# A change to a kernel

A Trainium2 kernel in raw Bass. Each change is traced through the code before it is run; then its result is given, and at the end why.

## The inputs

From the reference program:

~~~python
kernel_name = 'mk_gnn_resnorm_d1_gnn_r8_0f5931'
_drawn_inputs = setup_inputs
def setup_inputs(seed: int=0):
    np.random.seed(seed)
    _w = jnp.asarray
    def _rec_inputs():
        import jax
        import jax.numpy as jnp
        _gk = jax.random.key(seed)
        x = -0.0003713 + 1 * jax.random.normal(jax.random.fold_in(_gk, 1), (6250, 256), jnp.float32)
        src = jax.random.randint(jax.random.fold_in(_gk, 2), (200000,), 0, 6250, jnp.int32)
        dst = jnp.minimum((6250 * jax.random.uniform(jax.random.fold_in(_gk, 3), (200000,)) ** 2.0).astype(jnp.int32), 49999)
        _o = jnp.argsort(dst, stable=True)
        src = src[_o]
        dst = dst[_o]
        return (x, src, dst)
    x, src, dst = _rec_inputs()
    def _L0_gnn_setup():
        import jax, jax.numpy as jnp
        import numpy as np
        N = 6250
        E = 100000
        D_IN = 256
        D_H = 512
        D_OUT = 256
        key = jax.random.key(seed)
        ks = jax.random.split(key, 12)
        s = lambda d: 1.0 / np.sqrt(d)
        x = jax.random.normal(ks[0], (N, D_IN), dtype=jnp.float32)
        edge_index = jax.random.randint(ks[1], (2, E), 0, N, dtype=jnp.int64)
        W_rel = jax.random.uniform(ks[2], (D_IN, D_H), jnp.float32, -s(D_IN), s(D_IN))
        b_rel = jax.random.uniform(ks[3], (D_H,), jnp.float32, -s(D_IN), s(D_IN))
        W_root = jax.random.uniform(ks[4], (D_IN, D_H), jnp.float32, -s(D_IN), s(D_IN))
        W_ih = jax.random.uniform(ks[5], (4 * D_H, D_H), jnp.float32, -s(D_H), s(D_H))
        W_hh = jax.random.uniform(ks[6], (4 * D_H, D_H), jnp.float32, -s(D_H), s(D_H))
        b_ih = jax.random.uniform(ks[7], (4 * D_H,), jnp.float32, -s(D_H), s(D_H))
        b_hh = jax.random.uniform(ks[8], (4 * D_H,), jnp.float32, -s(D_H), s(D_H))
        W_fc = jax.random.uniform(ks[9], (D_H, D_OUT), jnp.float32, -s(D_H), s(D_H))
        b_fc = jax.random.uniform(ks[10], (D_OUT,), jnp.float32, -s(D_H), s(D_H))
        return {'x': x, 'edge_index': edge_index, 'W_rel': W_rel, 'b_rel': b_rel, 'W_root': W_root, 'W_ih': W_ih, 'W_hh': W_hh, 'b_ih': b_ih, 'b_hh': b_hh, 'W_fc': W_fc, 'b_fc': b_fc}
    _L0_gnn_all = _L0_gnn_setup()
    _L0_gnn_in = {k: v for k, v in _L0_gnn_all.items() if k in ('W_rel', 'b_rel', 'W_root', 'W_ih', 'W_hh', 'b_ih', 'b_hh', 'W_fc', 'b_fc')}
    del _L0_gnn_all
    return {'x': x, 'src': src, 'dst': dst, 'L0_gnn_W_rel': _L0_gnn_in['W_rel'], 'L0_gnn_b_rel': _L0_gnn_in['b_rel'], 'L0_gnn_W_root': _L0_gnn_in['W_root'], 'L0_gnn_W_ih': _L0_gnn_in['W_ih'], 'L0_gnn_W_hh': _L0_gnn_in['W_hh'], 'L0_gnn_b_ih': _L0_gnn_in['b_ih'], 'L0_gnn_b_hh': _L0_gnn_in['b_hh'], 'L0_gnn_W_fc': _L0_gnn_in['W_fc'], 'L0_gnn_b_fc': _L0_gnn_in['b_fc']}
def setup_inputs(seed=0):
    import zlib
    import numpy as np
    out = dict(_drawn_inputs(seed))
    spreads = {}
    factors = {'L0_gnn_b_rel': 36.09, 'L0_gnn_b_ih': 8.0, 'L0_gnn_b_hh': 8.0}
    for name, (base, spread) in spreads.items():
        noise = np.random.default_rng([zlib.crc32(name.encode()), seed]).standard_normal(out[name].shape)
        drawn = base * np.exp(spread * noise) if base else spread * noise
        out[name] = jnp.asarray(drawn.astype(out[name].dtype))
    for name, factor in factors.items():
        out[name] = (out[name] * factor).astype(out[name].dtype)
    return out
~~~

## The kernel

This version passes the check below. Parts that the changes do not touch are left out, as marked.

~~~python
from contextlib import ExitStack, nullcontext
import concourse.bass as bass
from concourse import mybir
N_NODES, N_EDGES = 6250, 200000
D_IN, D_H, D_OUT = 256, 512, 256
P = 128
TN = 125
GN = 2 * TN
GROUPS = N_NODES // GN
DENSE = 3
FIRST_TILE = 2 * DENSE
TILES = 2 * (GROUPS - DENSE)
WN = 10
SN = 5
GROUP_WINDOWS = GN // WN
WINDOWS = DENSE * GROUP_WINDOWS
SPANS = DENSE * GN // SN
FIRST_SLOTS, SLOTS = (2, 2, 2, 2), (2, 1, 2, 1)
SRC_HI = -(-N_NODES // P)
SCOLS = SN * SRC_HI
WCOLS = WN * SRC_HI
X_BATCH = 7
X_BATCHES = SRC_HI // X_BATCH
CHUNK = P
QC = 4
PQ = QC // 2
CHUNKS = -(-N_EDGES // CHUNK)
STEPS = -(-CHUNKS // QC)
CHUNK_COLS = STEPS * QC + QC
MAX_STEPS = TILES * (STEPS - 1) + 1
MAX_VISITS = TILES * STEPS
MAX_PAIRS = SPANS * STEPS
PAIRS = 4
QP, QPC = 98, 16
RING = 7
IDX_AHEAD = 1
HOTS = 4
D_ROW = 2 * D_IN
HIGH_BITS = -4096
XR = 4
X_WHOLE = N_NODES // P // XR
X_REST = N_NODES - X_WHOLE * XR * P
X_PIECES = X_WHOLE + 1
PARTS = 7
POOL_PIECES = 3
SP_PIECES, ACT_PIECES = (0, 1, 2, 3, 4, 5, 6, 8, 10), (7, 9, 11, 12)
KI, KH = D_IN // P, D_H // P
GATES = 3 * KH
BLOCKS = KH + GATES
BANKS = 3
EPS = 1e-5
T_MORE_A, T_MORE_B, T_STEPS, T_GROUP0, T_SPAN = 0, 64, 128, 129, 160
T_COLS = T_SPAN + SPANS
PACK = 2048
ALL_PARTS = ((0, 0), (0, 1), (1, 0), (1, 1))
TILE_0 = ((0, 0), None, (0, 1), None)
TILE_1 = ((1, 0), None, (1, 1), None)
class Turn:
    def __init__(self, n, group, t=None, parts=ALL_PARTS, w=None, wins=(0, 0, 0, 0), k=None, batches=(), begin=False, end=False):
        self.n, self.group, self.t, self.parts, self.w, self.wins = n, group, t, parts, w, wins
        self.k, self.batches, self.begin, self.end = k, batches, begin, end
def make_turns():
    turns, w, tile_group = [], 0, DENSE
    def tiles(**more):
        begun = turns and turns[-1].t is None
        turns.append(Turn(len(turns), tile_group, t=2 * (tile_group - DENSE), parts=TILE_1 if begun else ALL_PARTS, **more))
    for k in range(DENSE):
        past = (k + 1) * GROUP_WINDOWS
# ... lines 69 to 81 left out
        turns.append(Turn(len(turns), k, parts=TILE_0, k=k))
    turns.append(Turn(len(turns), tile_group, t=2 * (tile_group - DENSE), parts=TILE_1))
    return turns
TURNS = make_turns()
HEAD = len(TURNS)
FIRST = 1 + min(u.n for u in TURNS if u.t is None)
PERIOD = (HEAD - 1 - FIRST) // (DENSE - 1)
PERIOD_TILES = 2 * (PERIOD - 1)
def runs(i, past):
    out = []
    while i < past:
        j = i + 1
        while i >= 2 and TURNS[i].w is not None and j < past and TURNS[j].wins == TURNS[i].wins and TURNS[j].parts == TURNS[i].parts:
            j += 1
        out.append((i, j - i))
        i = j
    return out
FIRST_RUNS, PERIOD_RUNS = runs(0, FIRST), runs(FIRST, FIRST + PERIOD)
def next_tile(i):
    return TURNS[i].t if TURNS[i].t is not None else TURNS[i + 1].t
def gnn_kernel(nc, x, xT, xb, srcT, dstT, dstq, w_rel, w_root, w_ihT, w_fc, b_rel, b_ih, b_hh, b_fc, out):
    f32, f32r, i32, u16 = mybir.dt.float32, mybir.dt.float32r, mybir.dt.int32, mybir.dt.uint16
    bf16, f16 = mybir.dt.bfloat16, mybir.dt.float16
    ALU, ACT, AX = mybir.AluOpType, mybir.ActivationFunctionType, mybir.AxisListType
    ds = bass.ds
    x_parts = nc.dram_tensor("x_parts", (N_NODES, D_ROW), f32, kind="Internal").ap()
    with ExitStack() as ctx:
        def sb(name, shape, dt=f32):
            return ctx.enter_context(nc.sbuf_tensor(name, shape, dt))
        def pb(name, shape, dt=f32):
            return ctx.enter_context(nc.psum_tensor(name, shape, dt))
        def sem(name):
            return ctx.enter_context(nc.semaphore(name))
        iota_f = sb("iota_f", [P, P])
        iota_h = sb("iota_h", [P, SCOLS, 2], f16)
        tile_first = sb("tile_first", [P, TILES])
        span_key = sb("span_key", [P, SPANS])
        ident = sb("ident", [P, P])
        ones = sb("ones", [P, 1])
# ... lines 121 to 129 left out
        onehot = sb("onehot", [P, HOTS * QC, TN + 1], f32r)
# ... lines 131 to 167 left out
        parts = [wih_flat[:, i * size:(i + 1) * size] for i in range(3)] + [cell_flat[:, 0:size], w_sb[:, 0:size]]
        parts += [flat_a[:, 7900 + i * size:7900 + (i + 1) * size] for i in range(2)]
        parts = [piece.rearrange("p (r h d) -> p r h d", r=XR, h=2) for piece in parts]
# ... lines 171 to 175 left out
        def piece(i):
            return rest if i == X_WHOLE else parts[i % PARTS]
        def wait_split(engine, i):
            if i < POOL_PIECES:
                engine.wait_ge(piece_split_pool, i + 1)
            else:
                engine.wait_ge(piece_split_dve, i - POOL_PIECES + 1)
        def piece_source(i):
            return x_rest if i == X_WHOLE else x_body[:, i * XR:(i + 1) * XR, :]
        def piece_target(i):
            return x_parts_rest if i == X_WHOLE else x_parts_body[:, i * XR:(i + 1) * XR, :, :]
        below = flat_a[0:QP, 0:SPANS * QPC]
        counts = flat_a[0:QP, 7400:7400 + 2 * TILES + 2 * SPANS + 1]
        dst_i = hot_key[:, :, :, :, :].rearrange("p s q k c -> p (s q k c)")[:, 0:2 * CHUNK_COLS].bitcast(i32)
        row = flat_a[0:1, 3200:3200 + 10 * 200].rearrange("p (r c) -> p r c", r=10)
        row_i = flat_a[0:1, 6800:6800 + 200].bitcast(i32)
        tile_end = flat_a[:, 5300:5300 + TILES]
        span_first = flat_a[:, 5400:5400 + SPANS]
        span_end = flat_a[:, 5700:5700 + SPANS]
# ... lines 195 to 199 left out
        ps_win = pb("ps_win", [P, 512])
        ps_blk = [pb(f"ps_blk{b}", [P, 512]) for b in range(BANKS)]
        ps_tr = pb("ps_tr", [P, 512])
        ps_y = pb("ps_y", [P, 512])
# ... lines 204 to 209 left out
        piece_split_pool = sem("piece_split_pool")
        piece_split_dve = sem("piece_split_dve")
        raw_high = sem("raw_high")
        piece_out = [sem(f"piece_out{i}") for i in range(PARTS + 1)]
        const_made = sem("const_made")
        setup = sem("setup")
        counts_ready = sem("counts_ready")
        counted = sem("counted")
        table_ready = sem("table_ready")
        gate_bias_ready = sem("gate_bias_ready")
        idx_copied = sem("idx_copied")
        landed = [[sem(f"landed{k}_{j}") for j in range(QC)] for k in range(RING)]
        gathered = sem("gathered")
        steps_summed = sem("steps_summed")
        hot_ready = sem("hot_ready")
        hot_used = sem("hot_used")
# ... lines 226 to 255 left out
        def unpack(engine, regs, at):
            packed, first, past = regs
            engine.reg_load(packed, table[0:1, at:at + 1] if isinstance(at, int) else table[0:1, ds(at, 1)])
            engine.reg_alu(first, packed, PACK, ALU.python_divide)
            engine.reg_alu(past, first, -PACK, ALU.mult)
            engine.reg_add(past, past, packed)
            return engine.snap(first, min_val=0, max_val=CHUNKS - 1), engine.snap(past, min_val=1, max_val=CHUNKS)
        def next_pair(engine, pair, place, more):
            engine.reg_add(pair, pair, 1)
            engine.reg_add(place, place, 1)
            engine.reg_alu(more, place, PAIRS, ALU.is_lt)
            engine.reg_alu(place, place, more, ALU.mult)
        block = ctx.enter_context(nc.Block())
        @block.sync
        def _(sp):
            sp.dma_start(dstq_sb, dstq[0:QP * QPC * CHUNK].rearrange("(p c e) -> p c e", p=QP, c=QPC)).then_inc(dstq_in, 16)
            sp.dma_start(dst_next, dstq[QPC * CHUNK:(QP + 1) * QPC * CHUNK].rearrange("(p e) -> p e", p=QP)[:, 0:CHUNK]).then_inc(dstq_in, 16)
            sp.dma_start(src_sb[:, :], srcT).then_inc(edges_in, 16)
            sp.dma_start(dst_i, dstT).then_inc(edges_in, 16)
            sp.sem_inc(gathered, RING)
            for i in SP_PIECES:
                wait_split(sp, i)
                sp.dma_start(piece_target(i), piece(i)).then_inc(piece_out[i % PARTS], 16)
            for i in range(PARTS + 1):
                sp.wait_ge(piece_out[i], 16 * max(len(range(i, X_WHOLE, PARTS)), 1))
            sp.dma_start(wroot_sb[:, :, :], w_root.rearrange("(k p) n -> p k n", p=P)).then_inc(weights_in, 16)
            sp.dma_start(wrel_sb[:, :, :], w_rel.rearrange("(k p) n -> p k n", p=P)).then_inc(weights_in, 16)
# ... lines 283 to 295 left out
        def _(pool):
# ... lines 297 to 300 left out
            for nodes, base, unit in ((span_first, 0, SN), (span_end, SN, SN), (span_key, 0, SCOLS)):
                g.iota(nodes[:, :], pattern=[[unit, SPANS]], base=base, channel_multiplier=0, **imprecise).then_inc(const_made, 1)
            g.memset(ones[:, :], 1.0).then_inc(const_made, 1)
            g.iota(iota_f[:, :], pattern=[[1, P]], base=0, channel_multiplier=0, **imprecise).then_inc(const_made, 1)
            g.iota(iota_h[:, :, :], pattern=[[1, SCOLS], [0, 2]], base=0, channel_multiplier=0, **imprecise).then_inc(const_made, 1)
# ... lines 306 to 310 left out
            for i in range(POOL_PIECES):
                low = piece(i)[:, :, 1, :]
                pool.wait_ge(piece_high, i + 1)
                g.tensor_tensor(low, low, piece(i)[:, :, 0, :], ALU.subtract).then_inc(piece_split_pool, 1)
            pool.wait_ge(table_ready, 1)
            pool.wait_ge(edges_in, 32)
            steps = pool.value_load(table[0:1, T_STEPS:T_STEPS + 1], min_val=2 * TILES, max_val=MAX_STEPS)
            group0 = pool.value_load(table[0:1, T_GROUP0:T_GROUP0 + 1], min_val=0, max_val=2 * STEPS)
            def chunk_of(s):
                return pool.snap(((s + group0) % STEPS) * QC, min_val=0, max_val=(STEPS - 1) * QC)
            def copy_index(chunk, k, j):
                g.tensor_copy(idx[:, k % RING, j:j + 1], src_sb[:, ds(chunk + j, 1)]).then_inc(idx_copied, 1)
            for k in range(IDX_AHEAD):
                chunk = chunk_of(pool.snap(0 * steps + k))
                for j in range(QC):
                    copy_index(chunk, k, j)
            for k in range(RING):
# ... lines 328 to 330 left out
                if ahead >= RING:
                    for j in range(QC):
                        pool.wait_ge(landed[ahead - RING][j], 16)
                pool.sem_inc(steps_begun, 1)
                for j in range(QC):
# ... lines 336 to 339 left out
            for i in range(PARTS + 1):
                pool.wait_ge(piece_out[i], 16 * max(len(range(i, X_WHOLE, PARTS)), 1))
            with pool.Fori(1, (steps + (RING - 1)) // RING) as r:
                for k in range(RING):
# ... lines 344 to 354 left out
            for k in range(RING):
                for j in range(QC):
                    pool.wait_ge(landed[k][j], ((steps + (RING - 1)) // RING) * 16)
        @block.tensor
        def _(pe):
            mm = nc.tensor.matmul
            pe.sem_inc(steps_summed, RING)
            pe.sem_inc(hot_used, HOTS)
            pe.sem_inc(pairs_summed, PAIRS)
            pe.sem_inc(xs_used, 1)
            pe.wait_ge(const_made, 11)
            pe.wait_ge(counts_ready, 1)
            mm(ps_y[0:1, 0:2 * TILES + 2 * SPANS + 1], ones[0:QP, :], counts, start=True, stop=True).then_inc(counted, 1)
            pe.wait_ge(table_ready, 1)
            step_0 = pe.alloc_register("step_0")
            visit_0 = pe.alloc_register("visit_0")
            pair_0 = pe.alloc_register("pair_0")
            pe_regs = [pe.alloc_register(name) for name in ("packed", "first", "past")]
            place = pe.alloc_register("place")
            more_places = pe.alloc_register("more_places")
            pe.reg_mov(place, 0)
# ... lines 376 to 378 left out
            def marker(o):
                return mm(o[:, 0:1], zero_bf[:, 0:o.shape[0]], zero_bf[:, 0:1], start=False, stop=True)
            def windows(w0, n_windows):
                for i in range(n_windows):
                    w = w0 + i
                    bank = (ps_win, ps_tr)[i % 2]
                    pe.wait_ge(win_evac, w + (2 if i == 0 else 1))
                    mm(bank[:, 0:SCOLS], zero_bf[:, 0:P], zero_bf[:, 0:SCOLS], start=True, stop=False)
                    for side in range(2):
                        at = w * 2 + (T_SPAN + side)
                        o = bank[:, side * SCOLS:(side + 1) * SCOLS]
                        first, past = unpack(pe, pe_regs, at)
                        with pe.Fori(first, past, QC):
                            s = pe.snap(pair_0, min_val=0, max_val=MAX_PAIRS)
                            half = pe.snap(place, min_val=0, max_val=PAIRS - 1)
                            pe.wait_ge(pairs_ready, s + 1)
                            for j in range(QC):
                                last = mm(o, hot_lo[:, ds(half, 1), j // 2, :, j % 2].squeeze(1), hot_key[:, ds(half, 1), j // 2, :, j % 2].squeeze(1), start=False, stop=False)
                            last.then_inc(pairs_summed, 1)
                            next_pair(pe, pair_0, place, more_places)
                    marker(bank[:, 0:WCOLS]).then_inc(win_done, 1)
            product = ps_win[:, 0:KI * GN]
            def product_begin(k):
                pe.wait_ge(win_evac, k * GROUP_WINDOWS + (GROUP_WINDOWS + 2))
            def product_batch(k, i):
                pe.wait_ge(xs_in, (k * X_BATCHES + i) * 16 + 16)
                for b in range(X_BATCH):
                    for c in range(KI):
                        last = mm(ps_win[:, c * GN:(c + 1) * GN], xs[:, b, c * P:(c + 1) * P], adj[:, i * X_BATCH + b, :],
                                  start=(i == 0 and b == 0 and c == 0), stop=False)
                last.then_inc(xs_used, 1)
            def product_end():
                marker(product).then_inc(tr_done, 1)
            def visit(o, s, u, hot, first=False):
                slot = pe.snap((s % RING) * QC, min_val=0, max_val=(RING - 1) * QC)
                pe.wait_ge(gathered, s + (RING + 1))
                pe.wait_ge(hot_ready, u + 1)
                for j in range(QC):
                    ins = mm(o, onehot[:, hot * QC + j, 0:TN], rows[:, ds(slot + j, 1), :].squeeze(1), start=(first and j == 0), stop=False)
                    if j == 0 and not first:
                        ins.then_inc(steps_summed, 1)
                ins.then_inc(hot_used, 1)
            def part_sum(t, a, part):
                o = ps_agg[a][0:TN, :]
                col = (T_MORE_A, T_MORE_B)[part] + a
# ... lines 424 to 440 left out
            def transposes(t):
                pe.wait_ge(agg_evac, t + 4)
                for a in range(2):
                    for k in range(KI):
                        c = k * GN + a * TN
                        tr = nc.tensor.transpose(ps_tr[:, c:c + TN], agg_n[:, a, k * P:(k + 1) * P], ident[0:TN, 0:TN])
                tr.then_inc(tr_done, 1)
            def hidden_root(n, m):
                if m == 0:
                    pe.wait_ge(weights_in, 16 * 5)
                    pe.wait_ge(xt_in, n * 16 + 16)
                if m < BANKS:
                    pe.wait_ge(gate_done, n * GATES + (GATES - BANKS + m + 1))
                else:
                    pe.wait_ge(relu_done, n * KH + (m - BANKS + 1))
                for k in range(KI):
                    mm(ps_blk[m % BANKS][:, 0:GN], wroot_sb[:, k, m * P:(m + 1) * P], x_t[:, k, :], start=(k == 0), stop=False)
            def hidden_rel(n, m):
                pe.wait_ge(tr_evac, n + 1)
                for k in range(KI):
                    last = mm(ps_blk[m % BANKS][:, 0:GN], wrel_sb[:, k, m * P:(m + 1) * P], agg_t[:, k, :], start=False, stop=(k == KI - 1))
                last.then_inc(blk_ready, 1)
            def gates(n, j):
                if j == 0:
                    pe.wait_ge(relu_done, n * KH + KH)
                for which in range(3):
                    b = 3 * j + which
                    if b >= BANKS:
                        pe.wait_ge(gate_done, n * GATES + (GATES + b - BANKS + 1))
                    o = ps_blk[b % BANKS][:, 0:GN]
                    col = which * D_H + j * P
                    for k in range(KH):
                        last = mm(o, wih_sb[:, k, col:col + P], h_t[:, k, :], start=(k == 0), stop=(k == KH - 1))
                    last.then_inc(blk_ready, 1)
            def last_layer(n):
                pe.wait_ge(y_sum, n + 1)
                for k in range(KH):
                    pe.wait_ge(h2_done, n * KH + (k + 1))
                    for a in range(2):
                        last = mm(ps_y[0:TN, a * D_OUT:(a + 1) * D_OUT], sig_o[:, k, a * TN:(a + 1) * TN],
                                  wfc_sb[:, k, :], start=(k == 0 and a == 0), stop=(k == KH - 1 and a == 1))
                last.then_inc(y_ready, 1)
            def turn(n, t=None, parts=ALL_PARTS, first=False, dense=False, w=None, wins=(0, 0, 0, 0), k=None, batches=()):
                for j in range(KH):
                    if parts[j] is not None:
                        part_sum(t, *parts[j])
                    if not first:
                        gates(n - 1, j)
                    if wins[j] > 0:
                        windows(w, wins[j])
                        w = w + wins[j]
                    if j < len(batches):
                        product_batch(k, batches[j])
                hidden_root(n, 0)
                hidden_root(n, 1)
                if not first:
                    last_layer(n - 1)
                if w is not None:
                    pe.wait_ge(win_evac, w + 2)
                if not dense:
                    transposes(t)
                hidden_root(n, 2)
                for m in range(BANKS):
                    hidden_rel(n, m)
                hidden_root(n, 3)
                hidden_rel(n, 3)
            def turns(run, period=None):
                i, count = run
                u = TURNS[i]
                n, t, w, k = u.n, next_tile(i), u.w, u.k
                if period is not None:
                    n, t = period * PERIOD + n, period * PERIOD_TILES + t
                    w = None if w is None else period * GROUP_WINDOWS + w
                    k = None if k is None else pe.snap(period + k, min_val=0, max_val=DENSE - 1)
                if u.begin:
                    product_begin(k)
                if u.t is None:
                    product_end()
                if count == 1:
                    turn(n, t=t, parts=u.parts, first=(i == 0), dense=u.t is None, w=w, wins=u.wins, k=k, batches=u.batches)
                else:
                    with pe.Fori(0, count) as r:
                        turn(r + n, t=r * 2 + t, w=r * sum(u.wins) + w, wins=u.wins)
# ... lines 524 to 537 left out
        def _(act):
# ... lines 539 to 551 left out
            def load_xt(n, g):
                if not (isinstance(n, int) and n == 0):
                    act.wait_ge(blk_ready, n * BLOCKS - (BLOCKS - KH))
                act.dma_start(x_t[:, :, :], xT_v[ds(g, 1), :, :, :].squeeze(0)).then_inc(xt_in, 16)
            def load_xn(n, g):
                act.wait_ge(y_sum, n + 1)
                act.dma_start(x_n[:, :, :], x_v[ds(g, 1), :, :, :].squeeze(0)).then_inc(xn_in, 16)
            def load_batch(k, i):
                act.wait_ge(xs_used, k * X_BATCHES + (i + 1))
                act.dma_start(xs, xb_v[:, i * X_BATCH:(i + 1) * X_BATCH, :]).then_inc(xs_in, 16)
            def windows(w0, n_windows, first_node):
                for i in range(n_windows):
                    act.wait_ge(win_done, w0 + (i + 1))
                    c = first_node + i * WN
                    nc.scalar.activation(adj[:, :, c:c + WN].rearrange("p k d -> p d k"),
                                         (ps_win, ps_tr)[i % 2][:, 0:WCOLS].rearrange("p (d k) -> p d k", d=WN), ACT.Copy).then_inc(win_evac, 1)
            def copy_low(t, a):
                act.wait_ge(agg_done, t + (a + 1))
                nc.scalar.activation(agg_n[:, a, :], ps_agg[a][0:TN, D_IN:D_ROW], ACT.Copy).then_inc(low_copied, 1)
            def sums_t(n, ps):
                act.wait_ge(tr_done, n + 1)
                nc.scalar.activation(agg_t[:, :, :].rearrange("p k n -> p (k n)"), ps[:, 0:KI * GN], ACT.Copy).then_inc(tr_evac, 1)
            def relu(n):
                for m in range(KH):
                    act.wait_ge(blk_ready, n * BLOCKS + (m + 1))
                    nc.scalar.activation(h_t[:, m, :], ps_blk[m % BANKS][:, 0:GN], ACT.Relu, bias=brel_sb[:, m:m + 1]).then_inc(relu_done, 1)
            def tanh_cell(n, j):
                act.wait_ge(cell_done, n * KH + (j + 1))
                nc.scalar.activation(sig_i[:, j, :], tanh_g[:, j, :], ACT.Tanh).then_inc(tanh_c_done, 1)
            def gates(n, j):
                for which, (dst, bias, fn) in enumerate(((sig_i, bias_i, ACT.Sigmoid), (tanh_g, bias_g, ACT.Tanh),
                                                         (sig_o, bias_o, ACT.Sigmoid))):
                    b = 3 * j + which
                    act.wait_ge(blk_ready, n * BLOCKS + (KH + b + 1))
                    nc.scalar.activation(dst[:, j, :], ps_blk[b % BANKS][:, 0:GN], fn,
                                         bias=bg_sb[:, bias + j:bias + j + 1]).then_inc(gate_done, 1)
            def cell_tanhs(n, j):
                if j >= 1:
                    tanh_cell(n, j - 1)
                if j == KH - 1:
                    tanh_cell(n, j)
            def deviation(n):
                act.wait_ge(var_ready, n + 1)
                nc.scalar.activation(std[:, :], ve[:, :], ACT.Sqrt).then_inc(std_ready, 1)
            def store(n, g):
                act.wait_ge(out_ready, n + 1)
                act.dma_start(out_v[ds(g, 1), :, :, :].squeeze(0), y[:, :, :]).then_inc(y_free, 16)
            def turn(n, g, g1=None, g2=None, t=None, parts=ALL_PARTS, dense=False, w=None, wins=(0, 0, 0, 0), node=0, k=None, batches=()):
                if g2 is not None:
                    deviation(n - 2)
                load_xt(n, g)
                if batches:
                    load_batch(k, batches[0])
                if g1 is not None:
                    load_xn(n - 1, g1)
                for j in range(KH):
                    if parts[j] is not None and parts[j][1] == 1:
                        copy_low(t, parts[j][0])
                    if g1 is not None:
                        gates(n - 1, j)
                    if wins[j] > 0:
                        windows(w, wins[j], node)
                        w = w + wins[j]
                        node += wins[j] * WN
                    if g1 is not None:
                        cell_tanhs(n - 1, j)
                    if j + 1 < len(batches):
                        load_batch(k, batches[j + 1])
                    if j == 1 and g2 is not None:
                        store(n - 2, g2)
                sums_t(n, ps_win if dense else ps_tr)
                relu(n)
# ... lines 624 to 629 left out
            for i in range(PARTS + 1):
                act.wait_ge(piece_out[i], 16 * max(len(range(i, X_WHOLE, PARTS)), 1))
            act.wait_ge(gate_bias_ready, 1)
            order = [u.group for u in TURNS] + list(range(HEAD, GROUPS))
# ... lines 634 to 653 left out
        def _(dve):
# ... lines 655 to 658 left out
            def link(ins):
                n_setup[0] += 1
                ins.then_inc(setup, 1)
                dve.wait_ge(setup, n_setup[0])
            def high_part(i):
                dve.wait_ge(piece_in[i], 16)
                v.tensor_scalar(piece(i)[:, :, 0, :].bitcast(i32), piece(i)[:, :, 1, :].bitcast(i32),
                                HIGH_BITS, None, ALU.bitwise_and).then_inc(piece_high, 1)
            def low_part(i):
                low = piece(i)[:, :, 1, :]
                dve.wait_ge(piece_high, i + 1)
                v.tensor_tensor(low, low, piece(i)[:, :, 0, :], ALU.subtract).then_inc(piece_split_dve, 1)
            def split_pieces(first, past):
                high_part(first)
                for i in range(first, past):
                    if i + 1 < past:
                        high_part(i + 1)
                    low_part(i)
            def split_gathered(k):
                at, raw_top = ds(k * QC, QC), raw_tops[k % 2]
                for j in range(QC):
                    dve.wait_ge(landed[k][j], 16)
                if k >= 2:
                    dve.wait_ge(gathered, RING + k - 1)
                v.tensor_scalar(raw_top.bitcast(i32), rows_f[:, at, D_IN:D_ROW].bitcast(i32), HIGH_BITS, None, ALU.bitwise_and).then_inc(raw_high, 1)
                dve.wait_ge(raw_high, k + 1)
                v.tensor_copy(rows[:, at, 0:D_IN], raw_top)
                v.tensor_tensor(rows[:, at, D_IN:D_ROW], rows_f[:, at, D_IN:D_ROW], raw_top, ALU.subtract).then_inc(gathered, 1)
            link(v.memset(row[:, :, :], 0.0))
            link(v.memset(table[:, :], 0))
            dve.wait_ge(dstq_in, 32)
            v.tensor_reduce(chunk_stat[:, 0, 0:QPC], dstq_sb, AX.X, ALU.max).then_inc(setup, 1)
            v.tensor_reduce(chunk_stat[:, 1, 0:QPC], dstq_sb, AX.X, ALU.min).then_inc(setup, 1)
            v.tensor_reduce(chunk_stat[:, 1, QPC:QPC + 1], dst_next, AX.X, ALU.min).then_inc(setup, 1)
            n_setup[0] += 3
            dve.wait_ge(setup, n_setup[0])
            dve.wait_ge(const_made, 6)
            high_part(0)
            high_part(1)
            col = 0
            for n_ranges, bounds in ((TILES, (tile_first[0:QP, :], tile_end[0:QP, :])),
                                     (SPANS, (span_first[0:QP, :], span_end[0:QP, :]))):
                for n in range(2):
                    b3 = below[:, 0:n_ranges * QPC].rearrange("p (t c) -> p t c", c=QPC)
                    link(v.tensor_tensor(b3, chunk_stat[:, n, 0:QPC].unsqueeze(1).to_broadcast([QP, n_ranges, QPC]),
                                         bounds[n].unsqueeze(2).to_broadcast([QP, n_ranges, QPC]), ALU.is_lt))
                    link(v.tensor_reduce(counts[:, col:col + n_ranges], b3, AX.X, ALU.add))
                    col += n_ranges
            link(v.tensor_tensor(below[:, 0:QPC], chunk_stat[:, 0, 0:QPC], chunk_stat[:, 1, 1:QPC + 1], ALU.is_gt))
            v.tensor_reduce(counts[:, col:col + 1], below[:, 0:QPC], AX.X, ALU.add).then_inc(counts_ready, 1)
            high_part(2)
            dve.wait_ge(counted, 1)
            disorder = ps_y[0:1, col:col + 1]
            FLAG, LO, HI, END, GAP, BAD = 0, 1, 2, 3, 4, 5
            lo, hi = row[:, LO, 0:TILES], row[:, HI, 0:TILES]
            link(v.tensor_scalar(lo, ps_y[0:1, 0:TILES], float(CHUNKS - 1), None, ALU.min))
            link(v.scalar_tensor_tensor(hi, lo, 1.0, ps_y[0:1, TILES:2 * TILES], ALU.add, ALU.max))
            link(v.tensor_scalar(row_i[:, 1:TILES + 1], hi, float(QC - 1), None, ALU.add))
            link(v.tensor_copy(row_i[:, 0:1], lo[:, 0:1]))
            link(v.tensor_scalar(row_i[:, 0:TILES + 1], row_i[:, 0:TILES + 1], QC.bit_length() - 1, None, ALU.logical_shift_right))
            ends = row[:, END, 0:TILES + 1]
            link(v.tensor_copy(ends, row_i[:, 0:TILES + 1]))
            gap = row[:, GAP, 0:TILES]
            link(v.tensor_tensor(gap, ends[:, 1:TILES + 1], ends[:, 0:TILES], ALU.subtract))
            link(v.tensor_scalar(row[:, BAD, 0:TILES], gap, 2.0, None, ALU.is_lt))
            link(v.tensor_reduce(row[:, FLAG, 0:1], row[:, BAD, 0:TILES], AX.X, ALU.add))
            link(v.tensor_tensor(row[:, FLAG, 0:1], row[:, FLAG, 0:1], disorder, ALU.add))
            link(v.tensor_scalar(row[:, FLAG, 0:1], row[:, FLAG, 0:1], 1.0, None, ALU.min))
            flag, plain = row[:, FLAG, 0:1], row[:, FLAG, 1:2]
            link(v.tensor_scalar(plain, flag, -1.0, 1.0, ALU.mult, ALU.add))
            link(v.tensor_scalar(row[:, FLAG, 2:3], flag, float(STEPS - 1), None, ALU.mult))
            link(v.tensor_scalar(row[:, FLAG, 3:4], flag, float(CHUNKS), None, ALU.mult))
# ... lines 731 to 735 left out
            link(v.tensor_copy(row[:, BAD, 0:TILES], row_i[:, 0:TILES]))
            v.tensor_copy(table[:, T_MORE_A:T_MORE_A + TILES], row[:, BAD, 0:TILES]).then_inc(setup, 1)
            link(v.tensor_tensor(table[:, T_MORE_B:T_MORE_B + TILES], gap, row[:, BAD, 0:TILES], ALU.subtract))
            n_setup[0] += 1
            dve.wait_ge(setup, n_setup[0])
            v.tensor_scalar(table[:, T_GROUP0:T_GROUP0 + 1], ends[:, 0:1], float(STEPS - 1), plain, ALU.add, ALU.mult).then_inc(setup, 1)
            v.tensor_tensor(row[:, BAD, 0:1], ends[:, TILES:TILES + 1], ends[:, 0:1], ALU.subtract).then_inc(setup, 1)
            n_setup[0] += 2
            dve.wait_ge(setup, n_setup[0])
            link(v.tensor_scalar(row[:, BAD, 0:1], row[:, BAD, 0:1], 1.0, plain, ALU.add, ALU.mult))
            link(v.tensor_tensor(table[:, T_STEPS:T_STEPS + 1], row[:, BAD, 0:1], row[:, FLAG, 4:5], ALU.add))
            lo, hi = row[:, LO, 0:SPANS], row[:, HI, 0:SPANS]
            first, past = ps_y[0:1, 2 * TILES:2 * TILES + SPANS], ps_y[0:1, 2 * TILES + SPANS:2 * TILES + 2 * SPANS]
            link(v.tensor_scalar(lo, first, float(CHUNKS - 1), None, ALU.min))
            link(v.scalar_tensor_tensor(hi, lo, 1.0, past, ALU.add, ALU.max))
            link(v.tensor_scalar(hi, hi, row[:, FLAG, 3:4], None, ALU.max))
            link(v.tensor_scalar(lo, lo, plain, None, ALU.mult))
            link(v.scalar_tensor_tensor(row_i[:, 0:SPANS], hi, float(QC - 1), lo, ALU.add, ALU.subtract))
            link(v.tensor_scalar(row_i[:, 0:SPANS], row_i[:, 0:SPANS], QC.bit_length() - 1, None, ALU.logical_shift_right))
            link(v.tensor_copy(hi, row_i[:, 0:SPANS]))
            link(v.scalar_tensor_tensor(hi, hi, float(QC), lo, ALU.mult, ALU.add))
            link(v.tensor_scalar(hi, hi, -float(QC - 1), None, ALU.add))
            link(v.scalar_tensor_tensor(table[:, T_SPAN:T_SPAN + SPANS], lo, float(PACK), hi, ALU.mult, ALU.add))
            dve.sem_inc(table_ready, 1)
            split_pieces(3, PARTS)
            dve.wait_ge(edges_in, 32)
            v.tensor_copy(dst_u[:, :], dst_i).then_inc(setup, 1)
            v.tensor_scalar(src_part, src_sb[:, :], P - 1, None, ALU.bitwise_and).then_inc(setup, 1)
            v.tensor_scalar(src_high, src_sb[:, :], P.bit_length() - 1, None, ALU.logical_shift_right).then_inc(setup, 1)
            n_setup[0] += 3
            dve.wait_ge(setup, n_setup[0])
            link(v.tensor_copy(src_lo[:, :], src_part))
            link(v.tensor_scalar(wide, dst_u[:, :], float(DENSE * GN), float(SRC_HI), ALU.min, ALU.mult))
            link(v.tensor_tensor(key[:, :], wide, src_high, ALU.add))
            dve.wait_ge(bias_in, 16 * 4)
            v.tensor_tensor(bg_sb[:, :], bih_sb[:, :], bhh_sb[:, :], ALU.add).then_inc(gate_bias_ready, 1)
            dve.wait_ge(const_made, 9)
            split_pieces(PARTS, X_PIECES)
            for k in range(RING):
                split_gathered(k)
            group0 = dve.value_load(table[0:1, T_GROUP0:T_GROUP0 + 1], min_val=0, max_val=2 * STEPS)
            dve_regs = [dve.alloc_register(name) for name in ("packed", "first", "past")]
            place = dve.alloc_register("place")
            more_places = dve.alloc_register("more_places")
            dve.reg_mov(place, 0)
            step_0 = dve.alloc_register("step_0")
# ... lines 782 to 786 left out
            def span(w, side):
# ... lines 788 to 790 left out
                with dve.Fori(first, past, QC) as c:
# ... lines 792 to 802 left out
                    next_pair(dve, pair_0, place, more_places)
            def visit(t, s, u, hot):
                c = dve.snap(((s + group0) % STEPS) * QC, min_val=0, max_val=(STEPS - 1) * QC)
                nodes = tile_first[:, t:t + 1] if isinstance(t, int) else tile_first[:, ds(t, 1)]
                dve.wait_ge(hot_used, u + 1)
                v.scalar_tensor_tensor(onehot[:, ds(hot, QC), 0:TN],
                                       iota_f[:, 0:TN].unsqueeze(1).to_broadcast([P, QC, TN]), nodes,
                                       dst_u[:, ds(c, QC)].unsqueeze(2).to_broadcast([P, QC, TN]), ALU.add, ALU.is_equal).then_inc(hot_ready, 1)
            def part_hots(t, a, part):
                col = (T_MORE_A, T_MORE_B)[part] + a
                more = dve.value_load(table[0:1, t + col:t + col + 1] if isinstance(t, int) else table[0:1, ds(t + col, 1)], min_val=1, max_val=STEPS - 1)
                tile = t + a if isinstance(t, int) else dve.snap(t + a, min_val=0, max_val=TILES - 1)
                s0 = dve.snap(dve.snap(step_0, min_val=0, max_val=MAX_STEPS) + part, min_val=0, max_val=MAX_STEPS)
                u0 = dve.snap(visit_0, min_val=0, max_val=MAX_VISITS)
                n = dve.snap(more + (1 - part), min_val=1, max_val=STEPS)
                dve.wait_ge(hot_used, u0 + HOTS)
                dve.sem_inc(part_begun, 1)
                with dve.Fori(0, n) as i:
                    visit(tile, dve.snap(s0 + i, min_val=0, max_val=MAX_STEPS), dve.snap(u0 + i, min_val=0, max_val=MAX_VISITS),
                          dve.snap((i % HOTS) * QC, min_val=0, max_val=(HOTS - 1) * QC))
                dve.reg_add(step_0, step_0, more)
                dve.reg_add(visit_0, visit_0, n)
            def add_high(t, a):
                dve.wait_ge(low_copied, t + (a + 1))
                v.tensor_tensor(agg_n[:, a, :], ps_agg[a][0:TN, 0:D_IN], agg_n[:, a, :], ALU.add).then_inc(agg_evac, 1)
            def cell_product(n, j):
                dve.wait_ge(gate_done, n * GATES + (GATES + 3 * j + 2))
                v.tensor_tensor(tanh_g[:, j, :], sig_i[:, j, :], tanh_g[:, j, :], ALU.mult).then_inc(cell_done, 1)
            def out_gate(n, j):
                dve.wait_ge(gate_done, n * GATES + (GATES + 3 * j + 3))
                dve.wait_ge(tanh_c_done, n * KH + (j + 1))
                v.tensor_tensor(sig_o[:, j, :], sig_o[:, j, :], sig_i[:, j, :], ALU.mult).then_inc(h2_done, 1)
            def norm_stats(n):
                dve.wait_ge(xn_in, n * 16 + 16)
                v.tensor_tensor(x_n[:, :, :], x_n[:, :, :], bfc_sb[:, :].unsqueeze(1).to_broadcast([TN, 2, D_OUT]), ALU.add).then_inc(ln, 1)
                dve.wait_ge(y_ready, n + 1)
                if not (isinstance(n, int) and n == 0):
                    dve.wait_ge(y_free, n * 16)
                dve.wait_ge(ln, n * 6 + 1)
                v.tensor_tensor(y[:, :, :], ps_y[0:TN, :].rearrange("p (a n) -> p a n", a=2), x_n[:, :, :], ALU.add).then_inc(y_sum, 1)
                dve.wait_ge(y_sum, n + 2)
                for a in range(2):
# ... lines 845 to 849 left out
                dve.wait_ge(ln, n * 6 + 5)
                v.tensor_scalar(ve[:, :], mv[:, :, 1], EPS, None, ALU.add).then_inc(var_ready, 1)
            def normalise(n):
                dve.wait_ge(std_ready, n + 1)
                v.reciprocal(r0[:, :], std[:, :]).then_inc(ln, 1)
                dve.wait_ge(ln, n * 6 + 6)
                v.tensor_tensor(nt[:, :], r0[:, :], r0[:, :], ALU.mult).then_inc(setup, 1)
                dve.wait_ge(setup, n * 4 + (n_setup[0] + 1))
                v.tensor_tensor(std[:, :], nt[:, :], ve[:, :], ALU.mult).then_inc(setup, 1)
                dve.wait_ge(setup, n * 4 + (n_setup[0] + 2))
                v.tensor_scalar(nt[:, :], std[:, :], -0.5, 1.5, ALU.mult, ALU.add).then_inc(setup, 1)
                dve.wait_ge(setup, n * 4 + (n_setup[0] + 3))
                v.tensor_tensor(rstd[:, :], nt[:, :], r0[:, :], ALU.mult).then_inc(setup, 1)
                dve.wait_ge(setup, n * 4 + (n_setup[0] + 4))
                for a in range(2):
                    ins = v.tensor_scalar(y[:, a, :], y[:, a, :], mv[:, a, 0:1], rstd[:, a:a + 1], ALU.subtract, ALU.mult)
                ins.then_inc(out_ready, 1)
            def windows(w, n_windows):
                for i in range(n_windows):
                    for side in range(2):
                        span(w + i if isinstance(w, int) else dve.snap(w + i, min_val=0, max_val=WINDOWS - 1), side)
            def windows_at(w, wins, j):
                if wins[j] > 0:
                    windows(w + sum(wins[0:j]), wins[j])
            def turn(n, back=2, t=None, parts=ALL_PARTS, w=None, wins=(0, 0, 0, 0)):
                for j in range(KH):
                    if parts[j] is not None:
                        part_hots(t, *parts[j])
                    windows_at(w, wins, j)
                    if j == 0 and back >= 2:
                        normalise(n - 2)
                    if j >= 1 and parts[j - 1] is not None and parts[j - 1][1] == 1:
                        add_high(t, parts[j - 1][0])
                    if j >= 1 and back >= 1:
                        cell_product(n - 1, j - 1)
                    if j >= 2 and back >= 1:
                        out_gate(n - 1, j - 2)
                    if j == KH - 1 and parts[j] is not None and parts[j][1] == 1:
                        add_high(t, parts[j][0])
                if back >= 1:
                    cell_product(n - 1, 3)
                    out_gate(n - 1, 2)
                    out_gate(n - 1, 3)
                    norm_stats(n - 1)
            def turns(run, period=None):
                i, count = run
                u = TURNS[i]
                n, t, w, k = u.n, next_tile(i), u.w, u.k
                if period is not None:
                    n, t = period * PERIOD + n, dve.snap(period * PERIOD_TILES + t, min_val=0, max_val=TILES - 2)
                    w = None if w is None else period * GROUP_WINDOWS + w
                    if i == FIRST:
                        dve.wait_ge(xs_used, period * X_BATCHES + (X_BATCHES + 1))
                if count == 1:
                    turn(n, back=min(i, 2), t=t, parts=u.parts, w=w, wins=u.wins)
                else:
                    with dve.Fori(0, count) as r:
                        turn(r + n, t=dve.snap(r * 2 + t, min_val=0, max_val=TILES - 2), w=r * sum(u.wins) + w, wins=u.wins)
            for run in FIRST_RUNS:
                turns(run)
            with dve.Fori(0, DENSE - 1) as period:
                for run in PERIOD_RUNS:
                    turns(run, period)
            last_head = TURNS[HEAD - 1]
            turn(last_head.n, t=last_head.t, parts=last_head.parts)
# ... lines 915 to 929 left out
_INS = ["x", "xT", "xb", "srcT", "dstT", "dstq", "w_rel", "w_root", "w_ihT", "w_fc", "b_rel", "b_ih", "b_hh", "b_fc"]
def kernel(x, src, dst, L0_gnn_W_rel, L0_gnn_b_rel, L0_gnn_W_root, L0_gnn_W_ih, L0_gnn_W_hh, L0_gnn_b_ih, L0_gnn_b_hh,
# ... lines 932 to 936 left out
    def arr(a):
        return np.ascontiguousarray(np.asarray(a))
# ... lines 939 to 941 left out
    data = {
        "x": x, "xT": arr(x.T),
        "xb": np.concatenate([x, np.zeros((SRC_HI * P - N_NODES, D_IN), x.dtype)]),
        "srcT": arr(src_p.reshape(CHUNK_COLS, CHUNK).T),
        "dstT": arr(dst_p[:CHUNK_COLS * CHUNK].reshape(CHUNK_COLS, CHUNK).T),
        "dstq": dst_p,
# ... lines 948 to 953 left out
    for name in _INS:
        a = data[name]
        arrays[f"in_{name}"] = a
        args.append(nc.dram_tensor(f"in_{name}", a.shape, mb.dt.from_np(a.dtype), kind="ExternalInput").ap())
    args.append(nc.dram_tensor("out_0", (N_NODES, D_OUT), mb.dt.from_np(np.dtype("float32")), kind="ExternalOutput").ap())
# ... lines 959 to 962 left out
~~~

## The check

Each version is built for the chip and then run in the instruction-level simulator with its race detector on. The run must end, and the outputs must be finite and agree with the reference within bounds. A version can fail by a data race, a semaphore race, a deadlock, NaN or inf, wrong values, a read of memory that it has not written, or a refusal by the build. The simulator fills memory that was never written with NaN and refuses most reads of bytes that still belong to an earlier tile.

## Change 1, to the kernel above

~~~diff
--- before.py
+++ after.py
@@ -38,6 +38,7 @@
 D_ROW = 2 * D_IN
 HIGH_BITS = -4096
 XR = 4
+FIRST_HOTS = 3
 X_WHOLE = N_NODES // P // XR
 X_REST = N_NODES - X_WHOLE * XR * P
 X_PIECES = X_WHOLE + 1
@@ -213,8 +214,11 @@
         piece_out = [sem(f"piece_out{i}") for i in range(PARTS + 1)]
         const_made = sem("const_made")
         setup = sem("setup")
-        counts_ready = sem("counts_ready")
-        counted = sem("counted")
+        tile_counts = sem("tile_counts")
+        span_counts = sem("span_counts")
+        tiles_counted = sem("tiles_counted")
+        spans_counted = sem("spans_counted")
+        spans_ready = sem("spans_ready")
         table_ready = sem("table_ready")
         gate_bias_ready = sem("gate_bias_ready")
         idx_copied = sem("idx_copied")
@@ -363,9 +367,12 @@
             pe.sem_inc(pairs_summed, PAIRS)
             pe.sem_inc(xs_used, 1)
             pe.wait_ge(const_made, 11)
-            pe.wait_ge(counts_ready, 1)
-            mm(ps_y[0:1, 0:2 * TILES + 2 * SPANS + 1], ones[0:QP, :], counts, start=True, stop=True).then_inc(counted, 1)
+            pe.wait_ge(tile_counts, 1)
+            mm(ps_y[0:1, 0:2 * TILES + 1], ones[0:QP, :], counts[:, 0:2 * TILES + 1], start=True, stop=True).then_inc(tiles_counted, 1)
+            pe.wait_ge(span_counts, 1)
+            mm(ps_win[0:1, 0:2 * SPANS], ones[0:QP, :], counts[:, 2 * TILES + 1:2 * TILES + 1 + 2 * SPANS], start=True, stop=True).then_inc(spans_counted, 1)
             pe.wait_ge(table_ready, 1)
+            pe.wait_ge(spans_ready, 1)
             step_0 = pe.alloc_register("step_0")
             visit_0 = pe.alloc_register("visit_0")
             pair_0 = pe.alloc_register("pair_0")
@@ -695,20 +702,18 @@
             dve.wait_ge(const_made, 6)
             high_part(0)
             high_part(1)
-            col = 0
-            for n_ranges, bounds in ((TILES, (tile_first[0:QP, :], tile_end[0:QP, :])),
-                                     (SPANS, (span_first[0:QP, :], span_end[0:QP, :]))):
+            high_part(2)
+            def count_below(n_ranges, col, bounds):
                 for n in range(2):
                     b3 = below[:, 0:n_ranges * QPC].rearrange("p (t c) -> p t c", c=QPC)
                     link(v.tensor_tensor(b3, chunk_stat[:, n, 0:QPC].unsqueeze(1).to_broadcast([QP, n_ranges, QPC]),
                                          bounds[n].unsqueeze(2).to_broadcast([QP, n_ranges, QPC]), ALU.is_lt))
-                    link(v.tensor_reduce(counts[:, col:col + n_ranges], b3, AX.X, ALU.add))
-                    col += n_ranges
+                    link(v.tensor_reduce(counts[:, col + n * n_ranges:col + (n + 1) * n_ranges], b3, AX.X, ALU.add))
+            count_below(TILES, 0, (tile_first[0:QP, :], tile_end[0:QP, :]))
             link(v.tensor_tensor(below[:, 0:QPC], chunk_stat[:, 0, 0:QPC], chunk_stat[:, 1, 1:QPC + 1], ALU.is_gt))
-            v.tensor_reduce(counts[:, col:col + 1], below[:, 0:QPC], AX.X, ALU.add).then_inc(counts_ready, 1)
-            high_part(2)
-            dve.wait_ge(counted, 1)
-            disorder = ps_y[0:1, col:col + 1]
+            v.tensor_reduce(counts[:, 2 * TILES:2 * TILES + 1], below[:, 0:QPC], AX.X, ALU.add).then_inc(tile_counts, 1)
+            dve.wait_ge(tiles_counted, 1)
+            disorder = ps_y[0:1, 2 * TILES:2 * TILES + 1]
             FLAG, LO, HI, END, GAP, BAD = 0, 1, 2, 3, 4, 5
             lo, hi = row[:, LO, 0:TILES], row[:, HI, 0:TILES]
             link(v.tensor_scalar(lo, ps_y[0:1, 0:TILES], float(CHUNKS - 1), None, ALU.min))
@@ -721,6 +726,7 @@
             gap = row[:, GAP, 0:TILES]
             link(v.tensor_tensor(gap, ends[:, 1:TILES + 1], ends[:, 0:TILES], ALU.subtract))
             link(v.tensor_scalar(row[:, BAD, 0:TILES], gap, 2.0, None, ALU.is_lt))
+            link(v.tensor_scalar(row[:, BAD, 0:1], gap[:, 0:1], 2.0 * FIRST_HOTS, None, ALU.is_lt))
             link(v.tensor_reduce(row[:, FLAG, 0:1], row[:, BAD, 0:TILES], AX.X, ALU.add))
             link(v.tensor_tensor(row[:, FLAG, 0:1], row[:, FLAG, 0:1], disorder, ALU.add))
             link(v.tensor_scalar(row[:, FLAG, 0:1], row[:, FLAG, 0:1], 1.0, None, ALU.min))
@@ -744,8 +750,13 @@
             dve.wait_ge(setup, n_setup[0])
             link(v.tensor_scalar(row[:, BAD, 0:1], row[:, BAD, 0:1], 1.0, plain, ALU.add, ALU.mult))
             link(v.tensor_tensor(table[:, T_STEPS:T_STEPS + 1], row[:, BAD, 0:1], row[:, FLAG, 4:5], ALU.add))
+            dve.sem_inc(table_ready, 1)
+            split_pieces(POOL_PIECES, PARTS)
+            count_below(SPANS, 2 * TILES + 1, (span_first[0:QP, :], span_end[0:QP, :]))
+            dve.sem_inc(span_counts, 1)
+            dve.wait_ge(spans_counted, 1)
             lo, hi = row[:, LO, 0:SPANS], row[:, HI, 0:SPANS]
-            first, past = ps_y[0:1, 2 * TILES:2 * TILES + SPANS], ps_y[0:1, 2 * TILES + SPANS:2 * TILES + 2 * SPANS]
+            first, past = ps_win[0:1, 0:SPANS], ps_win[0:1, SPANS:2 * SPANS]
             link(v.tensor_scalar(lo, first, float(CHUNKS - 1), None, ALU.min))
             link(v.scalar_tensor_tensor(hi, lo, 1.0, past, ALU.add, ALU.max))
             link(v.tensor_scalar(hi, hi, row[:, FLAG, 3:4], None, ALU.max))
@@ -756,8 +767,7 @@
             link(v.scalar_tensor_tensor(hi, hi, float(QC), lo, ALU.mult, ALU.add))
             link(v.tensor_scalar(hi, hi, -float(QC - 1), None, ALU.add))
             link(v.scalar_tensor_tensor(table[:, T_SPAN:T_SPAN + SPANS], lo, float(PACK), hi, ALU.mult, ALU.add))
-            dve.sem_inc(table_ready, 1)
-            split_pieces(3, PARTS)
+            dve.sem_inc(spans_ready, 1)
             dve.wait_ge(edges_in, 32)
             v.tensor_copy(dst_u[:, :], dst_i).then_inc(setup, 1)
             v.tensor_scalar(src_part, src_sb[:, :], P - 1, None, ALU.bitwise_and).then_inc(setup, 1)
@@ -771,8 +781,6 @@
             v.tensor_tensor(bg_sb[:, :], bih_sb[:, :], bhh_sb[:, :], ALU.add).then_inc(gate_bias_ready, 1)
             dve.wait_ge(const_made, 9)
             split_pieces(PARTS, X_PIECES)
-            for k in range(RING):
-                split_gathered(k)
             group0 = dve.value_load(table[0:1, T_GROUP0:T_GROUP0 + 1], min_val=0, max_val=2 * STEPS)
             dve_regs = [dve.alloc_register(name) for name in ("packed", "first", "past")]
             place = dve.alloc_register("place")
@@ -808,16 +816,17 @@
                 v.scalar_tensor_tensor(onehot[:, ds(hot, QC), 0:TN],
                                        iota_f[:, 0:TN].unsqueeze(1).to_broadcast([P, QC, TN]), nodes,
                                        dst_u[:, ds(c, QC)].unsqueeze(2).to_broadcast([P, QC, TN]), ALU.add, ALU.is_equal).then_inc(hot_ready, 1)
-            def part_hots(t, a, part):
+            def part_hots(t, a, part, made=0):
                 col = (T_MORE_A, T_MORE_B)[part] + a
                 more = dve.value_load(table[0:1, t + col:t + col + 1] if isinstance(t, int) else table[0:1, ds(t + col, 1)], min_val=1, max_val=STEPS - 1)
                 tile = t + a if isinstance(t, int) else dve.snap(t + a, min_val=0, max_val=TILES - 1)
                 s0 = dve.snap(dve.snap(step_0, min_val=0, max_val=MAX_STEPS) + part, min_val=0, max_val=MAX_STEPS)
                 u0 = dve.snap(visit_0, min_val=0, max_val=MAX_VISITS)
-                n = dve.snap(more + (1 - part), min_val=1, max_val=STEPS)
-                dve.wait_ge(hot_used, u0 + HOTS)
+                n = dve.snap(more + (1 - part), min_val=made + 1, max_val=STEPS)
+                if made == 0:
+                    dve.wait_ge(hot_used, u0 + HOTS)
                 dve.sem_inc(part_begun, 1)
-                with dve.Fori(0, n) as i:
+                with dve.Fori(made, n) as i:
                     visit(tile, dve.snap(s0 + i, min_val=0, max_val=MAX_STEPS), dve.snap(u0 + i, min_val=0, max_val=MAX_VISITS),
                           dve.snap((i % HOTS) * QC, min_val=0, max_val=(HOTS - 1) * QC))
                 dve.reg_add(step_0, step_0, more)
@@ -871,10 +880,10 @@
             def windows_at(w, wins, j):
                 if wins[j] > 0:
                     windows(w + sum(wins[0:j]), wins[j])
-            def turn(n, back=2, t=None, parts=ALL_PARTS, w=None, wins=(0, 0, 0, 0)):
+            def turn(n, back=2, t=None, parts=ALL_PARTS, w=None, wins=(0, 0, 0, 0), made=0):
                 for j in range(KH):
                     if parts[j] is not None:
-                        part_hots(t, *parts[j])
+                        part_hots(t, *parts[j], made=made if j == 0 else 0)
                     windows_at(w, wins, j)
                     if j == 0 and back >= 2:
                         normalise(n - 2)
@@ -901,10 +910,14 @@
                     if i == FIRST:
                         dve.wait_ge(xs_used, period * X_BATCHES + (X_BATCHES + 1))
                 if count == 1:
-                    turn(n, back=min(i, 2), t=t, parts=u.parts, w=w, wins=u.wins)
+                    turn(n, back=min(i, 2), t=t, parts=u.parts, w=w, wins=u.wins, made=FIRST_HOTS if i == 0 else 0)
                 else:
                     with dve.Fori(0, count) as r:
                         turn(r + n, t=dve.snap(r * 2 + t, min_val=0, max_val=TILES - 2), w=r * sum(u.wins) + w, wins=u.wins)
+            for k in range(RING):
+                split_gathered(k)
+                if k < FIRST_HOTS:
+                    visit(0, dve.snap(0 * group0 + k), dve.snap(0 * group0 + k), k * QC)
             for run in FIRST_RUNS:
                 turns(run)
             with dve.Fori(0, DENSE - 1) as period:
~~~

### Trace

1. The hunks in order.
- A constant `FIRST_HOTS = 3` is added.
- `counts_ready` and `counted` are replaced by `tile_counts`, `span_counts`, `tiles_counted`, `spans_counted`, `spans_ready`.
- PE: one counting matmul into `ps_y` becomes two, 89 columns into `ps_y` and 300 columns into `ps_win`. A wait on `spans_ready` is added.
- DVE: `high_part(2)` moves up. Counting becomes `count_below`, called for tiles only. The disorder count lands at column 88.
- DVE: `row[:, BAD, 0:1]` is rewritten with threshold 6.
- DVE: `table_ready` and `split_pieces(3, 7)` move ahead of the span counting, and span bounds are read from `ps_win`. `spans_ready` closes that stage.
- DVE: the `split_gathered` loop moves below the function definitions, with `visit` for hots 0 to 2 between its trips.
- `part_hots` and `turn` get `made`. It drops one wait and starts the loop at 3 on turn 0.

2. Sizes. GROUPS = 25, TILES = 44, SPANS = 750/5 = 150. `counts` has 88 + 300 + 1 = 389 columns at `flat_a` 7400 to 7789. Tile counts take columns 0:44 and 44:88, disorder takes 88, spans take 89:239 and 239:389. The PE slices `counts[:, 0:89]` and `counts[:, 89:389]` match. The span output is 300 fp32, 1200 bytes of one 2 KiB bank.

3. Does PE read tile counts before they land? Each reduce in `count_below` goes through `link`, which waits on `setup`. The disorder reduce increments `tile_counts` itself, so all 89 columns have landed at `pe.wait_ge(tile_counts, 1)`. DVE next waits `tiles_counted`, so the later rewrite of `below[:, 0:2400]` cannot meet the disorder reduce still reading it.

4. Span counts end with a `link`, then `dve.sem_inc(span_counts, 1)`. The Trainium skill's PSUM page warns that a sequencer increment alone does not mean earlier engine work completed. Here the increment follows `dve.wait_ge(setup, n_setup[0])` for the last reduce, so the wait supplies the completion. The same shape holds for `table_ready` after the linked T_STEPS write, and for `spans_ready` after the linked T_SPAN write.

5. Is `ps_win` free? The span matmul is its first printed use. DVE reads it only after `spans_counted`, which is attached to the matmul. PE next writes `ps_win` in `windows` or the product, after `pe.wait_ge(spans_ready, 1)`, and every DVE read of the bank was linked before that. ACT reads it only after `win_done` or `tr_done`. While PE writes `ps_win`, DVE is at or before the wait on `spans_counted` and reads no PSUM, and the banks differ anyway. `scalar_tensor_tensor(hi, lo, 1.0, past, ...)` has one PSUM tensor input, as required.

6. `flat_a` overlaps with the moved splitting: `below` 0:2400, `row` 3200:5200, span bounds 5400:5850, `row_i` 6800:7000, `counts` 7400:7789, pieces 5 and 6 at 7900:11996. Splitting pieces 3 to 6 before the span counts touches none of the count bytes. `row[:, FLAG, 3:4]` and `plain` are still intact for the span stage, since the intervening lines write neither. ACT's copies in `windows` write `adj` only after `win_done`, which PE signals after `spans_ready`.

7. Piece order. `piece_high` still counts 0, 1, 2, then 3 to 6, then 7 on. Pool waits `i + 1` for its three. `low_part(3)` waits 4, and `piece_split_dve` still starts with piece 3. `wait_split` is satisfied in the same order.

8. Can the new handshake cycle? PE waits `const_made` 11 and `tile_counts`; DVE reaches `tile_counts` needing `const_made` 6, `dstq_in`, `piece_in[0..2]`. Then PE waits `span_counts`; DVE reaches it after pieces 3 to 6, whose loads go to fresh buffers by the printed layout. Then DVE waits `spans_counted`, which PE issues at once. Neither side waits for a later event of the other. The issuers of `piece_in` are left out, but these are first uses.

9. Pool now starts at `table_ready` while spans are still being counted. It reads T_STEPS = 128 and T_GROUP0 = 129, both written and waited for; DVE later writes columns 160 to 309. The bytes do not meet. Pool gathers into `rows` earlier than before. Whether `chunk_stat`, still read by the span counts, shares bytes with `rows` or `idx` stands in omitted lines; nothing printed says so.

10. First hots. Does turn 0 begin with tile 0, part (0,0)? The first `tiles()` call has `turns` empty, so `ALL_PARTS` and t = 0; `runs` cannot merge index 0 because it needs `i >= 2`. `TURNS[0]` construction is partly left out. `visit(0, k, k, k * QC)` writes slots 0, 4, 8 of `onehot`, with s = u = 0, 1, 2. `part_hots` then runs i = 3: s = 3, u = 3, slot 12. At i = 4, slot 0, it waits `hot_used` 5, meaning visit 0 was consumed. The last i is n - 1. Registers `step_0` and `visit_0` advance by the full `more` and `n`, matching PE's count. No hot is duplicated or skipped.

11. The dropped wait was `hot_used >= 0 + 4`. PE performs `pe.sem_inc(hot_used, HOTS)` at its start as one increment of 4. The visits wait 1, 2, 3, then 4, all met by it. The PE matmul that can raise it to 5 needs `hot_ready` 1, which follows the first wait. A single engine increments it in order, so no wait is met by competing increments. `part_begun` now follows three `hot_ready` increments. PE's `part_sum` is partly omitted, but `visit` waits `hot_ready` u + 1 by count, so early increments only satisfy it sooner.

12. Inputs of the early visits: `iota_f` and `tile_first` precede `const_made` 9 by the unchanged wait; exact numbering is partly omitted, but old visits depended on the same wait. `dst_u` was waited for through `setup`. `group0` is loaded before use. `0 * group0 + k` has the form Pool uses with `steps`.

13. Is n at least 4? Tile 0 covers nodes 750 to 874. Under the squared distribution the edges number about 200000 × (0.3742 - 0.3464) ≈ 5550, or 43 chunks, about 11 groups of four. gap[0] is about 10 or 11, above 6, so `plain` stays 1. Part A is about half, 5, and n is about 6. With gap exactly 6, halves of 3 give n = 4. A smaller gap sets the flag and takes the full-range path.

14. The `split_gathered` move: `rows` and `raw_tops` keep their waits, `gathered` still rises from RING by one per trip, and PE waits s + 8. PE can start visit 0 after trip 0, reading `rows` slot 0 while DVE splits slot 1; different slots. Could `raw_tops` share bytes with `onehot`? Two tops of 4 × 256 fp32 are 2048 columns, while `onehot` has 16 × 126 = 2016, so the pair does not fit there. The definition itself is omitted, and one top alone could fit.

15. Weighing. Every printed handshake closes. The riskiest new access is the hot written between gathered splits, closed by the single `pe.sem_inc(hot_used, HOTS)` and the loop start at `made`. What remains is possible aliasing in omitted lines: `raw_tops` with `onehot`, or `chunk_stat` with the gather targets. The forecast is a pass.

Verdict before the run: it passes the check (chance of passing: 80 in 100).

### Result

The version passed the check. It also gave the right result on a Trainium2 chip.

## Why change 1 passed

A near version read memory that it had not written, or went out of bounds:

~~~text
RuntimeError: Attempt to read data for sbuf tensor onehot (id: 21) accessed memory that's uninitialized
~~~

From that version to this one:

~~~diff
--- before.py
+++ after.py
@@ -918,5 +918,5 @@
                 split_gathered(k)
                 if k < FIRST_HOTS:
-                    visit(0, dve.snap(0 * group0 + k), dve.snap(0 * group0 + k), k)
+                    visit(0, dve.snap(0 * group0 + k), dve.snap(0 * group0 + k), k * QC)
             for run in FIRST_RUNS:
                 turns(run)
~~~

The most fragile new piece is the hot argument of `visit(0, ..., k * QC)`. `visit` writes `onehot[:, ds(hot, QC), 0:TN]`, so `hot` is a column-block start: 0, 4, 8 for k = 0, 1, 2. The loop in `part_hots` then begins at `made` = 3 with `(i % HOTS) * QC` = 12. PE reads four blocks per visit, `onehot[:, hot * QC + j, 0:TN]`. Together the four visits fill blocks 0 to 15.

The near version passed `k`. Its three early visits wrote blocks 0:4, 1:5 and 2:6, and the loop wrote 12:16. Blocks 6 to 11 stayed unwritten, so a second visit on PE that reads blocks 4 to 7 meets 6 and 7 unwritten. The message names `onehot` as uninitialized, which fits; that this was the very read is likely, as the message gives no index.

The dropped `hot_used` wait is safe: the early visits wait for 1, 2, 3 and i = 3 waits for 4, all met by `pe.sem_inc(hot_used, HOTS)` before any hot is consumed. i = 4 waits for 5, the first consumption. The rule comes from the code: writer and reader must address the same blocks.

The trace in hindsight. The forecast was right. Step 10 decided it, with `onehot` starts 0, 4, 8 and then 12, and step 11 closed the dropped wait.



Steps 9, 10, 11, 12 and 14 rested partly on left-out lines: the places of `chunk_stat` and `raw_tops`, `TURNS[0]`, part of PE's `part_sum`, and the `const_made` numbering. Step 13's edge counts are estimates.

The pass shows no uninitialized or racing access from those overlaps in the simulator, and the chip run gave the right result. The fallback with `gap` below 6 is not run as far as shown.

To carry over. When the first trips of a ring-buffer loop are peeled off and issued early, check that each peeled call passes the index in the callee's unit (slot number or slot times width), that the loop resumes at the next slot, and that the slot waits count the same.
